# A change to a kernel

A Trainium2 kernel in Tile for eight cores. Each change is traced through the code before it is run; then its result is given, and at the end why.

## The inputs

From the reference program:

~~~python
kernel_name = 'mk_seq_postln_d1_jaxref_r4_e3fa3f'
~~~

The reference program's inputs, by name, type and shape, before any split over the cores:

~~~text
L0_attn_x: bfloat16 [4, 1024, 256]
L0_attn_w_wave: bfloat16 [256, 24]
L0_attn_b_wave: bfloat16 [24]
L0_attn_w_query: bfloat16 [256, 128]
L0_attn_b_query: bfloat16 [128]
L0_attn_key_weight: bfloat16 [16]
L0_attn_w_se1: bfloat16 [256, 64]
L0_attn_b_se1: bfloat16 [64]
L0_attn_w_se2: bfloat16 [64, 256]
L0_attn_b_se2: bfloat16 [256]
L0_attn_w_out: bfloat16 [256, 256]
L0_ffn_ln1_w: bfloat16 [256]
L0_ffn_ln1_b: bfloat16 [256]
L0_ffn_w_qkv: bfloat16 [256, 768]
L0_ffn_w_proj: bfloat16 [256, 256]
L0_ffn_ln2_w: bfloat16 [256]
L0_ffn_ln2_b: bfloat16 [256]
L0_ffn_gate_w: bfloat16 [256, 8]
L0_ffn_gate_b: bfloat16 [8]
L0_ffn_w1: bfloat16 [8, 256, 1024]
L0_ffn_w2: bfloat16 [8, 1024, 256]
~~~

## The kernel

This version passes the check below. Parts that the changes do not touch are left out, as marked.

~~~python
from contextlib import ExitStack
import numpy as np
import ml_dtypes
from concourse import bass, mybir
from concourse.libnrt import (
    PhysicalAddress,
    get_dma_mask_from_physical,
    logical_to_physical_core_id,
)
F32 = mybir.dt.float32
BF = mybir.dt.bfloat16
F16 = mybir.dt.float16
I16 = mybir.dt.int16
I32 = mybir.dt.int32
ALU = mybir.AluOpType
ACTF = mybir.ActivationFunctionType
AX = mybir.AxisListType
ET = mybir.EngineType
ALL = [list(range(8))]
MAGIC = 12582912.0
KBIG = float(2.0**100)
SHIFT = -35.0
NX = 7
NS = (8 + NX) * 64
NCH = (NS + 127) // 128
def input_shard_spec():
    return {"L0_attn_x": (("core_a", "core_b"), None, None)}
def send_to(tc, cc, sem, dst_rank, out_for, src):
    for arm in tc.SwitchCoreId([ET.Pool], n=256):
        me = arm.logical % 8
        to = dst_rank(me)
        if to is None:
            continue
        phys = logical_to_physical_core_id(arm.logical - me + to, arm.node_id_4, trn_type="TRN2")
        pa = PhysicalAddress.from_phys(phys)
        mask = get_dma_mask_from_physical(arm.pa.phys, phys)
        cc.remote_dma_fused(
            [
                bass.RemoteDMATransfer(
                    dma_engine_mask=mask,
                    srcs=[src],
                    dsts=[bass.Dst(out_for(me), rid=pa.rid, pnc=pa.pnc, write_sem=sem.sem)],
                    alu_op=bass.HOSTGEN_ALU_COPY,
                )
            ]
        )
def pair_engines():
    n = {
        bin(
            get_dma_mask_from_physical(
                logical_to_physical_core_id(r, 0, trn_type="TRN2"),
                logical_to_physical_core_id(r ^ 1, 0, trn_type="TRN2"),
            )
        ).count("1")
        for r in range(128)
    }
    assert len(n) == 1, n
    return n.pop()
def gather_arms(tc, cc, sem, every, cols, src):
    for arm in tc.SwitchCoreId([ET.Pool], n=256):
        me = arm.logical % 8
        first = logical_to_physical_core_id(arm.logical - me, arm.node_id_4, trn_type="TRN2")
        if me:
            pa = PhysicalAddress.from_phys(first)
            cc.remote_dma_fused(
                [
                    bass.RemoteDMATransfer(
                        dma_engine_mask=get_dma_mask_from_physical(arm.pa.phys, first),
# ... lines 69 to 80 left out
def kernel(tc, ins, outs):
    nc = tc.nc
    V, S, P, T, SP = nc.vector, nc.scalar, nc.gpsimd, nc.tensor, nc.sync
    out = outs[0]
    A = {k: v[tuple(slice(None) for _ in v.shape)] for k, v in ins.items()}
# ... lines 86 to 97 left out
    sg = np.concatenate([np.arange(17), -np.arange(1, 17)]).astype(np.float32)
    slot_of = lambda p: (p % 64) // 16
    e8 = np.arange(8, dtype=np.float32)
    def rep(a):
        return np.broadcast_to(np.asarray(a, np.float32).reshape(1, -1), (128, np.asarray(a).size))
    cols, tabs, at = {}, [], 4
    for nme, tab in [
        ("sg", rep(sg)),
        ("asg", rep(np.abs(sg))),
        ("tie", rep(8 - e8)),
        ("slotp", p128[:, None] + 128.0 * np.arange(NCH)[None]),
        ("nmq", -(slot_of(p128) == 1).astype(np.float32)[:, None]),
        ("nmk", -(slot_of(p128) == 2).astype(np.float32)[:, None]),
        ("mA", (p128 < 64).astype(np.float32)[:, None]),
        ("mB", (p128 >= 64).astype(np.float32)[:, None]),
        ("blk", rep(np.repeat(np.arange(NX), 8))),
        ("e64", rep(64 * e8)),
# ... lines 115 to 118 left out
    ]:
        cols[nme] = slice(at, at + tab.shape[1])
        tabs.append(tab)
        at += tab.shape[1]
    stat = np.concatenate(tabs, 1).astype(np.float32)
    cf_np = np.stack([np.concatenate([tt[h], stat], 1) for h in range(2)]).astype(np.float32)
    NCF = cf_np.shape[2]
# ... lines 126 to 139 left out
    with ExitStack() as st:
        cp = st.enter_context(tc.tile_pool(name="const", bufs=1))
        sb = st.enter_context(tc.tile_pool(name="sb", bufs=1))
        wk = st.enter_context(tc.tile_pool(name="wk", bufs=2))
        stq, sta, stb = ExitStack(), ExitStack(), ExitStack()
        pb = stb.enter_context(tc.tile_pool(name="pb", bufs=1, side="right"))
        pq = stq.enter_context(tc.tile_pool(name="pq", bufs=1, side="right"))
        pa = sta.enter_context(tc.tile_pool(name="pa", bufs=1))
        pp = st.enter_context(tc.tile_pool(name="pp", bufs=1, space=bass.MemoryType.PSUM))
        def ps(tag, dt=F32):
            w = (1024 if tag == "big" else 512) * (1 if dt == F32 else 2)
            return pp.tile([128, w], dt, name=tag, tag=tag, bufs=2)
        def ld(shape, dt, src, name, eng=None):
            t = cp.tile(shape, dt, name=name)
            (eng or SP).dma_start(out=t[:], in_=src)
            return t
        xw = pa.tile([128, 7, 256], BF, name="xw")
        def ldx(lb, eng):
            row = half * (128 * (7 - 2 * lb)) + 128 * lb
            eng.dma_start(out=xw[:, lb, :], in_=x[0, bass.ds(row, 128), :])
        dum = cp.tile([128, 1], F32, name="dum")
        V.memset(dum[:], 0.0)
        cb = ld([128, 448], BF, cb_d[:, :], "cb", S)
        idb, i2, upper, ones128 = cb[:, 0:128], cb[:, 128:192], cb[:, 192:320], cb[:, 320:448]
        wwq = cp.tile([128, 2, 152], BF, name="wwq")
        S.dma_start(out=wwq[:, :, 0:24], in_=A["L0_attn_w_wave"].rearrange("(k p) n -> p k n", p=128))
        last_w = S.dma_start(out=wwq[:, :, 24:152], in_=A["L0_attn_w_query"].rearrange("(k p) n -> p k n", p=128))
        with tc.issue_after(last_w.ins):
            S.activation(dum[:], dum[:], ACTF.Exp)
        bwq = cp.tile([1, 152], BF, name="bwq")
        S.dma_start(out=bwq[:, 0:24], in_=A["L0_attn_b_wave"].unsqueeze(0))
        S.dma_start(out=bwq[:, 24:152], in_=A["L0_attn_b_query"].unsqueeze(0))
        for lb in range(4):
            ldx(lb, SP)
        kwb = cp.tile([128, 16], BF, name="kwb")
        S.dma_start(out=kwb[:], in_=A["L0_attn_key_weight"].unsqueeze(0).partition_broadcast(128))
        cf = cp.tile([128, NCF], F32, name="cf")
        SP.dma_start(out=cf[:], in_=cf_d[bass.ds(half, 1), :, :].rearrange("a p k -> p (a k)"))
        jc = pa.tile([128, 896], F32, name="jc")
# ... lines 179 to 183 left out
        C = lambda n: cf[:, cols[n]]
# ... lines 185 to 190 left out
        vecs = cp.tile([128, 2, 8], BF, name="vecs")
# ... lines 192 to 196 left out
        ones1 = cp.tile([1, 128], BF, name="ones1")
        V.memset(ones1[:], 1.0)
        xaug = pa.tile([128, 7, 8, 33], BF, name="xaug")
        P.memset(xaug[:, :, :, 32:33], 1.0)
        wqk = cp.tile([128, 2, 2, 2, 128], BF, name="wqk")
        for lb in range(7):
            P.tensor_copy(xaug[:, lb, :, 0:32], xw[:, lb, :].rearrange("p (h d) -> p h d", h=8))
        xT = pa.tile([128, 2, 512], BF, name="xT")
        hsb = pa.tile([128, 4, 152], F32, name="hsb")
        for kk in range(4):
            pt = ps("small", BF)
            for c in range(2):
                T.transpose(pt[:, c * 128 : c * 128 + 128], xw[:, kk, c * 128 : c * 128 + 128], idb)
            V.tensor_copy(xT[:, :, kk * 128 : kk * 128 + 128], pt[:, 0:256].rearrange("p (c t) -> p c t", c=2))
            pj = ps("acc")
            for c in range(2):
                T.matmul(pj[:, 0:152], lhsT=xT[:, c, kk * 128 : kk * 128 + 128], rhs=wwq[:, c, :], start=(c == 0), stop=False)
            T.matmul(pj[:, 0:152], lhsT=ones1[:], rhs=bwq[:], start=False, stop=True)
            S.copy(hsb[:, kk, :], pj[:, 0:152])
        th0 = pa.tile([128, 4, 152], F32, name="th0")
        u = pa.tile([128, 4, 152], F32, name="u")
        for cs in (slice(0, 24), slice(24, 152)):
            S.activation(th0[:, :, cs], hsb[:, :, cs], ACTF.Tanh, scale=0.5)
            V.scalar_tensor_tensor(u[:, :, cs], th0[:, :, cs], 1.0, hsb[:, :, cs], ALU.add, ALU.mult)
        tw = pa.tile([128, 4, 24], F32, name="tw")
        S.activation(tw[:], u[:, :, 0:24], ACTF.Tanh, scale=0.25)
        S.activation(tw[:, :, 8:16], u[:, :, 8:16], ACTF.Tanh, scale=0.5)
        uq = pa.tile([128, 32, 16], F32, name="uq")
        V.tensor_tensor(
# ... lines 226 to 230 left out
        qk2 = sb.tile([128, 4, 8], F32, name="qk2")
        V.tensor_reduce(qk2[:].rearrange("p k h -> p (k h)"), uq[:], AX.X, ALU.add)
        r3 = sb.tile([128, 4, 3], F32, name="r3")
        V.tensor_reduce(r3[:].rearrange("p k g -> p (k g)"), tw[:].rearrange("p k (g h) -> p (k g) h", g=3), AX.X, ALU.add)
        sc = sb.tile([128, 12, 4], F32, name="sc")
        f, ph, dec, cc_, finv, dinv, nb, hf2, fd, fb = (sc[:, i, :] for i in range(10))
# ... lines 237 to 239 left out
        V.scalar_tensor_tensor(nb, cc_, -1.0, finv, ALU.mult, ALU.mult)
        V.tensor_scalar(hf2, finv, 0.5, None, ALU.mult)
        V.tensor_scalar(dec, r3[:, :, 2], 4.75 / 8, 5.25, ALU.mult, ALU.add)
        V.tensor_scalar(dec, dec, 0.1, None, ALU.max)
        V.reciprocal(dinv, dec)
        V.tensor_tensor(fd, f, dinv, ALU.mult)
        V.tensor_scalar(fb, f, 0.125, None, ALU.mult)
        def b8(ap):
            return ap.unsqueeze(2).broadcast_to([128, 4, 8])
        b0 = sb.tile([128, 4, 8], F32, name="b0")
        V.tensor_tensor(b0[:], qk2[:], b8(fb), ALU.mult)
        abf = sb.tile([128, 4, 8], F16, name="abf")
        V.scalar_tensor_tensor(abf[:], b0[:], -1e-12, b8(fd), ALU.add, ALU.subtract)
        pos = pa.tile([128, 4, 33], F32, name="pos")
        def b33(ap):
            return ap.unsqueeze(2).broadcast_to([128, 4, 33])
# ... lines 256 to 259 left out
        va = pa.tile([128, 4, 33], F32, name="va")
        vd = pa.tile([128, 4, 33], F32, name="vd")
        V.tensor_scalar(va[:], pos[:], 0.0, None, ALU.is_ge)
        V.scalar_tensor_tensor(vd[:], pos[:], 1024.0, va[:], ALU.is_lt, ALU.mult)
        V.scalar_tensor_tensor(va[:], vd[:], -100.0, absb, ALU.mult, ALU.add)
        nmin = sb.tile([128, 4], F32, name="nmin")
        V.tensor_reduce(nmin[:], va[:], AX.X, ALU.min)
        nneg = sb.tile([128, 4], F32, name="nneg")
        V.tensor_scalar(nneg[:], nmin[:], -1.0, -100.0, ALU.mult, ALU.add)
        tn = sb.tile([128, 4, 8], F32, name="tn")
        V.tensor_tensor(tn[:], abf[:], b8(nneg[:]), ALU.mult)
        mbf = sb.tile([128, 4, 8], F16, name="mbf")
        V.scalar_tensor_tensor(mbf[:], abf[:], -16.0, tn[:], ALU.mult, ALU.min)
        def plain_denominators():
            bb = sb.tile([128, 4, 8], F32, name="bb")
            P.tensor_tensor(bb[:], abf[:], b8(fd), ALU.add)
            nv = pa.tile([128, 4, 17], F32, name="nv")
            P.tensor_copy(nv[:, :, 0:1], vd[:, :, 0:1])
            P.tensor_tensor(nv[:, :, 1:17], vd[:, :, 1:17], vd[:, :, 17:33], ALU.add)
            zz = pa.tile([128, 32, 17], F32, name="zz")
            zp = sb.tile([128, 4, 8], F32, name="zp")
# ... lines 281 to 297 left out
        vecf = cp.tile([128, 2, 8], F32, name="vecf")
        P.tensor_copy(vecf[:, :, 0:5], vecs[:, :, 0:5])
        hb2 = cp.tile([128, 2], F32, name="hb2")
        P.tensor_scalar(hb2[:], vecf[:, :, 0], 0.5, 0.0, ALU.mult, ALU.add)
        b1f = cp.tile([64, 2], F32, name="b1f")
        P.tensor_copy(b1f[:, 0:1], bse1[:])
        P.tensor_scalar(b1f[:, 1:2], bse1[:], 0.5, 0.0, ALU.mult, ALU.add)
        gw = cp.tile([128, 2, 8], F32, name="gw")
        gb1 = cp.tile([1, 8], F32, name="gb1")
        on1f = cp.tile([1, 128], F32, name="on1f")
        x1 = sb.tile([128, 4, 256], F32, name="x1")
        xn_own = sb.tile([128, 2, 2, 2, 256], BF, name="xn_own")
        xn_rem = sb.tile([128, 2, 2, 2, 256], BF, name="xn_rem")
        vaug = sb.tile([128, 8, 16, 17], F16, name="vaug")
        qs = pq.tile([128, 2, 2, 8, 256], BF, name="qs")
        ks = pq.tile([128, 4, 8, 256], BF, name="ks")
# ... lines 314 to 326 left out
        SPLIT = [(i, c) for i in range(2) for c in range(2)]
        def proj_qk(src, pr, side, qk, hi_eng):
            pj = ps("small")
# ... lines 330 to 338 left out
            hl = wk.tile([128, 2, 512], BF, name="hl", bufs=4)
            (S.copy if hi_eng is S else V.tensor_copy)(hl[:, 0, :], pj[:, 0:512])
            V.tensor_tensor(hl[:, 1, :], pj[:, 0:512], hl[:, 0, :], ALU.subtract)
            for slot, part in enumerate((0, 0, 1) if qk else (0, 1, 0)):
                for hp in range(2):
                    rows = slice(64 * hp + 16 * slot, 64 * hp + 16 * slot + 16)
                    if qk:
                        dst = ks[rows, side * 2 + pr, :, :].rearrange("d (g c) t -> d g (c t)", c=2)
                    else:
                        dst = qs[rows, pr, hp, :, :].rearrange("d (g c) t -> d g (c t)", c=2)
                    last = SP.dma_start(out=dst, in_=hl[64 * hp : 64 * hp + 64, part, :])
            return last.ins
        def proj_v(src, pr, side, hi_eng):
            jbs = slice(side * 4 + 2 * pr, side * 4 + 2 * pr + 2)
            pv = ps("small")
            for j in range(2):
                for n, (i, c) in enumerate(SPLIT):
                    T.matmul(
                        pv[:, j * 256 : j * 256 + 256],
                        lhsT=src[:, i, c, j * 128 : j * 128 + 128],
                        rhs=wqkv[:, c, 512:768],
                        start=(j == 0 and n == 0),
                        stop=(j == 1 and n == 3),
                        skip_group_check=True,
                    )
            pvv = pv[:, 0:512].rearrange("p (j h d) -> p j h d", j=2, h=16)
            (S.copy if hi_eng is S else V.tensor_copy)(vaug[:, jbs, :, 0:16], pvv)
        def prep(kk):
            W = 128 * (4 + kk)
            mid = pa.tile([128, 896], F32, name="mid", bufs=2)
            S.activation(mid[:, :W], jc[:, :W], ACTF.Identity, scale=finv[:, kk : kk + 1], bias=nb[:, kk : kk + 1])
            s0 = pa.tile([128, 896], BF, name="s0", bufs=2)
            V.tensor_scalar(s0[:, :W], mid[:, :W], MAGIC, -MAGIC, ALU.add, ALU.add)
            V.tensor_scalar(s0[:, :W], s0[:, :W], 16.0, -16.0, ALU.min, ALU.max)
            (P if kk < 2 else V).tensor_tensor(mid[:, :W], mid[:, :W], s0[:, :W], ALU.subtract)
            n0 = pa.tile([128, 896], BF, name="n0", bufs=1)
            V.tensor_scalar(n0[:, :W].bitcast(I16), s0[:, :W].bitcast(I16), 0x7FFF, None, ALU.bitwise_and)
            V.tensor_scalar(mid[:, :W].bitcast(I32), mid[:, :W].bitcast(I32), 0x7FFFFFFF, None, ALU.bitwise_and)
            miss = pa.tile([128, 896], BF, name="miss", bufs=1)
            V.tensor_scalar(miss[:, :W], mid[:, :W], hf2[:, kk : kk + 1], 15.5 * KBIG, ALU.is_gt, ALU.mult)
            nK = pa.tile([128, 896], BF, name="nK", bufs=2)
            V.tensor_tensor(nK[:, :W], miss[:, :W], n0[:, :W], ALU.add)
            oK = pa.tile([128, 896], BF, name="oK", bufs=2)
            on_k = V.tensor_scalar(oK[:, :W], miss[:, :W], 1.0 / 15.5, 1.0, ALU.mult, ALU.add)
            i2b = i2.unsqueeze(1).broadcast_to([128, 8, 64])
            Da = pa.tile([128, 8, 64], F16, name="Da", bufs=2)
            (V if kk == 0 else P).tensor_tensor(Da[:], i2b, abf[:, kk, :].unsqueeze(2).broadcast_to([128, 8, 64]), ALU.mult)
            Dm = pa.tile([128, 8, 64], F16, name="Dm", bufs=2)
            P.tensor_tensor(Dm[:], i2b, mbf[:, kk, :].unsqueeze(2).broadcast_to([128, 8, 64]), ALU.mult)
            return nK, oK, Da, Dm, on_k.ins
        def attend_units(kk, nK, oK, Da, Dm, _, acc):
            nblk = 4 + kk
            def one(jb):
                E = pa.tile([128, 8, 128], F16, name="E", bufs=4)
                def score():
                    zps = ps("big")
                    jsl = slice(jb * 128, jb * 128 + 128)
                    for lh, rh, first in ((nK, Da, True), (oK, Dm, False)):
                        for v in range(2):
                            r = slice(64 * v, 64 * v + 64)
# ... lines 399 to 405 left out
                    S.activation(
                        E[:].rearrange("p h (v t) -> p v h t", v=2),
                        zps[:].rearrange("p (v h t) -> p v h t", v=2, h=8),
                        ACTF.Exp,
                    )
                def values():
                    for h in range(8):
                        T.matmul(
                            acc[:, h * 33 : h * 33 + 33],
                            lhsT=E[:, h, :],
                            rhs=xaug[:, jb, h, :],
                            start=(jb == 0 and h == 0),
                            stop=(jb == nblk - 1 and h == 7),
                            skip_group_check=True,
                        )
                return score, values
            return [one(jb) for jb in range(nblk)]
        def attend(kk, *pr):
            acc = ps("acc")
            for score, values in attend_units(kk, *pr, acc):
                score()
                values()
            return acc
        def finish(k0, accs, zp):
            nj = len(accs)
            F = 128 * nj
            nm = f"_{nj}"
            den = wk.tile([128, nj, 8], F32, name="den" + nm)
            on = pa.tile([128, nj, 256], F16, name="on" + nm, bufs=2)
            for j in range(nj):
                av = accs[j][:, 0:264].rearrange("p (h d) -> p h d", h=8)
                V.scalar_tensor_tensor(den[:, j, :], zp[:, k0 + j, :], 1e-8, av[:, :, 32], ALU.mult, ALU.add)
                V.reciprocal(den[:, j, :], den[:, j, :])
# ... lines 439 to 444 left out
            yield
            pt = ps("small", F16)
            for j in range(nj):
                for c in range(2):
                    o = c * F + j * 128
                    T.transpose(pt[:, o : o + 128], on[:, j, c * 128 : c * 128 + 128], id16)
            oT = pa.tile([128, 2, F], F16, name="oT" + nm, bufs=2)
            V.tensor_copy(oT[:], pt[:, 0 : 2 * F].rearrange("p (c t) -> p c t", c=2))
            yield
            p1 = ps("small")
            for c in range(2):
                T.matmul(p1[0:64, 0:F], lhsT=wse1[:, c, :], rhs=oT[:, c, :], start=(c == 0), stop=(c == 1))
            t1 = pa.tile([64, F], F32, name="t1" + nm, bufs=2)
            S.activation(t1[:], p1[0:64, 0:F], ACTF.Tanh, scale=0.5, bias=b1f[:, 1:2])
            h1 = pa.tile([64, F], F32, name="h1" + nm, bufs=2)
            V.tensor_scalar(h1[:], p1[0:64, 0:F], b1f[:, 0:1], None, ALU.add)
            s1 = pa.tile([64, F], F16, name="s1" + nm, bufs=2)
            V.scalar_tensor_tensor(s1[:], t1[:], 1.0, h1[:], ALU.add, ALU.mult)
            yield
            p2 = ps("small")
            for c in range(2):
                T.matmul(p2[:, c * F : c * F + F], lhsT=wse2[:, c * 128 : c * 128 + 128], rhs=s1[:], start=True, stop=True)
            t2 = pa.tile([128, 2, F], F32, name="t2" + nm, bufs=2)
            o2 = pa.tile([128, 2, F], F16, name="o2" + nm, bufs=2)
            for c in range(2):
                S.activation(t2[:, c, :], p2[:, c * F : c * F + F], ACTF.Tanh, scale=0.25, bias=hb2[:, c : c + 1])
                V.scalar_tensor_tensor(o2[:, c, :], t2[:, c, :], 1.0, oT[:, c, :], ALU.add, ALU.mult)
            yield
            p3 = ps("small")
            for j in range(nj):
                for c in range(2):
# ... lines 476 to 482 left out
            t3 = pa.tile([128, nj, 256], F32, name="t3" + nm, bufs=2)
            S.activation(t3[:].rearrange("p j n -> p (j n)"), p3[:, 0 : 256 * nj], ACTF.Tanh, scale=0.25)
            g3 = pa.tile([128, nj, 256], F32, name="g3" + nm, bufs=2)
            V.scalar_tensor_tensor(g3[:], t3[:], 1.0, p3[:, 0 : 256 * nj].rearrange("p (j n) -> p j n", j=nj), ALU.add, ALU.mult)
            mv = wk.tile([128, nj, 2], F32, name="mvp" + nm)
            for j in range(nj):
                V.scalar_tensor_tensor(g3[:, j, :], g3[:, j, :], 0.25, xw[:, k0 + j, :], ALU.mult, ALU.add)
                st6 = wk.tile([128, 6], F32, name="st6")
                V.bn_stats(st6[:], g3[:, j, :])
                V.bn_aggr(mv[:, j, :], st6[:])
            rs = wk.tile([128, 4, nj], F32, name="rsp" + nm)
            V.tensor_scalar(rs[:, 0, :], mv[:, :, 1], 1.0 + 1e-5, 1e-10, ALU.mult, ALU.add)
            V.tensor_scalar(rs[:, 1, :], mv[:, :, 1], 1e-5, None, ALU.add)
            P.tensor_tensor(rs[:, 2:4, :].rearrange("p a j -> p (a j)"), rs[:, 0:2, :].rearrange("p a j -> p (a j)"), eps[:, 0 : 2 * nj], ALU.pow)
            xh = wk.tile([128, nj, 256], F32, name="xhp" + nm)
# ... lines 498 to 501 left out
            yield
            pt2 = ps("small")
            for j in range(nj):
                for c in range(2):
                    o = c * F + j * 128
                    T.matmul(pt2[:, o : o + 128], lhsT=xh[:, j, c * 128 : c * 128 + 128], rhs=id32, start=True, stop=True)
            xf = wk.tile([128, 2, F], F32, name="xfp" + nm)
            pr, tl = k0 // 2, slice((k0 % 2) * 128, (k0 % 2) * 128 + F)
            V.tensor_scalar(xf[:, 0, :], pt2[:, 0:F], vecf[:, 0, 1:2], vecf[:, 0, 2:3], ALU.mult, ALU.add)
            S.activation(xf[:, 1, :], pt2[:, F : 2 * F], ACTF.Identity, scale=vecf[:, 1, 1:2], bias=vecf[:, 1, 2:3])
            for c in range(2):
                V.tensor_copy(xn_own[:, pr, 0, c, tl], xf[:, c, :])
                V.tensor_tensor(xn_own[:, pr, 1, c, tl], xf[:, c, :], xn_own[:, pr, 0, c, tl], ALU.subtract)
        def run(g):
            for _ in g:
                pass
        def send_piece(p):
            send_to(tc, cc1, cc1.sems[p], lambda me: me ^ 1, lambda me: xn_rem[:, p].rearrange("p i c t -> p (i c t)"), xn_own[:, p].rearrange("p i c t -> p (i c t)"))
        pr = prep(0)
        acc0 = attend(0, *pr)
        pr = prep(1)
        acc1 = attend(1, *pr)
        with tc.issue_after(pr[4]):
            zp = plain_denominators()
        P.memset(vaug[:, :, :, 16:17], 1.0)
        pr2 = prep(2)
        pr3 = prep(3)
# ... lines 529 to 539 left out
        ones32 = cp.tile([128, 128], F32, name="ones32")
        P.memset(ones32[:], 1.0)
        gwf = cp.tile([128, 2, 8], F32, name="gwf")
        gwc = cp.tile([128, 2, 8], F32, name="gwc")
        for c in range(2):
            P.tensor_scalar(gwf[:, c, :], gw[:, c, :], vecf[:, c, 3:4], 0.0, ALU.mult, ALU.add)
            P.tensor_scalar(gwc[:, c, :], gw[:, c, :], vecf[:, c, 4:5], 0.0, ALU.mult, ALU.add)
        c12 = cp.tile([128, 16], F32, name="c12")
        def gate_consts():
            pc12 = ps("small")
            for c in range(2):
                T.matmul(pc12[:, 0:8], lhsT=ones32[:], rhs=gwf[:, c, :], start=(c == 0), stop=(c == 1))
            for c in range(2):
                T.matmul(pc12[:, 8:16], lhsT=ones32[:], rhs=gwc[:, c, :], start=(c == 0), stop=False)
            T.matmul(pc12[:, 8:16], lhsT=on1f[:], rhs=gb1[:], start=False, stop=True)
            V.tensor_copy(c12[:], pc12[:, 0:16])
        y16 = sb.tile([128, 4, 256], F16, name="y16")
        s12 = sb.tile([128, 4, 256], F32, name="s12")
        xb2 = sb.tile([128, 4, 256], BF, name="xb2")
        lg = sb.tile([128, 4, 8], F32, name="lg")
        oh = sb.tile([128, 4, 8], BF, name="oh")
        def unit(acc, it, piece, hh, j, first, last):
            jb = 2 * piece + j
            pe = pb.tile([128, 8, 128], BF, name="pe", bufs=4)
            def score():
                sps = ps("big")
                for g4 in range(4):
                    T.matmul(
                        sps[:, g4 * 256 : g4 * 256 + 256],
                        lhsT=ks[:, piece, hh * 4 + g4, j * 128 : j * 128 + 128],
                        rhs=qs[:, it // 2, :, hh * 4 + g4, (it % 2) * 128 : (it % 2) * 128 + 128],
                        start=True,
                        stop=True,
                    )
                last_exp[:] = [S.activation(pe[:].rearrange("p h n -> p (h n)"), sps[:], ACTF.Exp, scale=0.25).ins]
            def values():
                for h8 in range(8):
                    h = hh * 8 + h8
                    T.matmul(
                        acc[:, h * 17 : h * 17 + 17],
                        lhsT=pe[:, h8, :],
                        rhs=vaug[:, jb, h, :],
                        start=(first and h8 == 0),
                        stop=(last and h8 == 7),
                        skip_group_check=True,
                    )
            return score, values
        def units_of(acc, it, pieces, first, last):
            l = [(p, hh, j) for p in pieces for hh in range(2) for j in range(2)]
            return [unit(acc, it, p, hh, j, first and n == 0, last and n == len(l) - 1) for n, (p, hh, j) in enumerate(l)]
        def normalise(acc, it):
            av = acc[:, 0:272].rearrange("p (h d) -> p h d", h=16)
            rd = wk.tile([128, 16], F32, name="rd")
            V.reciprocal(rd[:], av[:, :, 16])
            V.tensor_tensor(
                y16[:, it, :].rearrange("p (h d) -> p h d", h=16),
                av[:, :, 0:16],
                rd[:].unsqueeze(2).broadcast_to([128, 16, 16]),
                ALU.mult,
            )
        def gate(it):
            pt = ps("small", F16)
            for c in range(2):
                T.transpose(pt[:, c * 128 : c * 128 + 128], y16[:, it, c * 128 : c * 128 + 128], id16)
            yT = wk.tile([128, 2, 128], F16, name="yT")
            V.tensor_copy(yT[:], pt[:, 0:256].rearrange("p (c t) -> p c t", c=2))
            yield
            p4 = ps("small")
            for c in range(2):
                T.matmul(p4[:, 0:256], lhsT=yT[:, c, :], rhs=wproj[:, c, :], start=(c == 0), stop=(c == 1))
            x2 = wk.tile([128, 256], F32, name="x2")
            V.tensor_tensor(x2[:], p4[:, 0:256], x1[:, it, :], ALU.add)
            yield
            pt2 = ps("small")
            for c in range(2):
                T.matmul(pt2[:, c * 128 : c * 128 + 128], lhsT=x2[:, c * 128 : c * 128 + 128], rhs=id32, start=True, stop=True)
            st6 = wk.tile([128, 6], F32, name="st6")
            V.bn_stats(st6[:], x2[:])
            mv = wk.tile([128, 2], F32, name="mv")
            V.bn_aggr(mv[:], st6[:])
            rs = wk.tile([128, 4], F32, name="rs")
            V.tensor_scalar(rs[:, 0:1], mv[:, 1:2], 1e-5, None, ALU.add)
            P.tensor_tensor(rs[:, 1:2], rs[:, 0:1], eps[:, 0:1], ALU.pow)
            xf = wk.tile([128, 2, 128], F32, name="xf")
            V.tensor_copy(xf[:], pt2[:, 0:256].rearrange("p (c t) -> p c t", c=2))
            V.tensor_scalar(rs[:, 2:3], mv[:, 0:1], -1.0, None, ALU.mult)
            P.tensor_scalar(xb2[:, it, :], x2[:], mv[:, 0:1], rs[:, 1:2], ALU.subtract, ALU.mult)
            P.tensor_tensor(s12[:, it, :], x2[:], x1[:, it, :], ALU.add)
            yield
            pl = ps("small")
            for c in range(2):
                T.matmul(pl[:, 0:8], lhsT=xf[:, c, :], rhs=gwf[:, c, :], start=(c == 0), stop=(c == 1))
            lt = wk.tile([128, 8], F32, name="lt")
            V.scalar_tensor_tensor(lt[:], c12[:, 0:8], rs[:, 2:3], pl[:, 0:8], ALU.mult, ALU.add)
            V.scalar_tensor_tensor(lg[:, it, :], lt[:], rs[:, 1:2], c12[:, 8:16], ALU.mult, ALU.add)
            mx = wk.tile([128, 2], F32, name="mx")
            V.tensor_reduce(mx[:, 0:1], lg[:, it, :], AX.X, ALU.max)
            key = wk.tile([128, 8], F32, name="key")
            V.scalar_tensor_tensor(key[:], lg[:, it, :], mx[:, 0:1], C("tie"), ALU.is_equal, ALU.mult)
            V.tensor_reduce(mx[:, 1:2], key[:], AX.X, ALU.max)
            V.tensor_scalar(oh[:, it, :], key[:], mx[:, 1:2], None, ALU.is_equal)
        w12, last_q, last_exp = [], [], []
        def late_loads():
# ... lines 643 to 645 left out
            pw = st.enter_context(tc.tile_pool(name="pw", bufs=1))
            w1t = pw.tile([128, 8 * 2 * 1024], BF, name="w1t")
            w2t = pw.tile([128, 8 * 8 * 256], BF, name="w2t")
            w12.extend((w1t, w2t))
            with tc.issue_after(last_q[0]):
                for e in range(8):
                    SP.dma_start(
# ... lines 653 to 659 left out
        def last_k():
            cc1.wait_inc(cc1.sems[1], pair_engines(), acquire=[xn_rem[:, 1]])
            proj_qk(xn_rem[:, 1], 1, 1, 1, V)
        def mark(g, after=None):
            done = []
            def step():
                if not done and next(g, 0) == 0:
                    done.append(1)
                    if after:
                        after()
            return step
        class Pipe:
            def __init__(self):
                self.behind, self.n = [], 0
            def go(self, units, at):
                for n, u in enumerate(units):
                    score, values = u
                    score()
                    self.behind.append(values)
                    if len(self.behind) > 2:
                        self.behind.pop(0)()
                    for f in at.get(n, ()):
                        f()
            def flush(self):
                while self.behind:
                    self.behind.pop(0)()
        with tc.manual_schedule(engines={ET.PE}):
            pipe = Pipe()
            f01 = finish(0, (acc0, acc1), zp)
            next(f01)
            s01 = mark(f01, lambda: send_piece(0))
            acc2 = ps("acc")
            pipe.go(attend_units(2, *pr2, acc2), {0: [s01], 1: [s01], 3: [s01], 5: [s01]})
            acc3 = ps("acc")
            pipe.go(attend_units(3, *pr3, acc3), {3: [s01], 6: [gate_consts]})
            pipe.flush()
            f23 = finish(2, (acc2, acc3), zp)
            next(f23)
            s23 = mark(f23, lambda: send_piece(1))
            proj_qk(xn_own[:, 0], 0, 0, 1, S)
            proj_qk(xn_own[:, 0], 0, 0, 0, S)
            s23()
            proj_v(xn_own[:, 0], 0, 0, S)
            s23()
            s23()
            cc1.wait_inc(cc1.sems[0], pair_engines(), acquire=[xn_rem[:, 0]])
            proj_qk(xn_rem[:, 0], 0, 1, 1, S)
            s23()
            proj_v(xn_rem[:, 0], 0, 1, V)
            accs = [ps("acc"), ps("acc")]
            l = [u for n, p in enumerate((0, 2)) for it in range(2) for u in units_of(accs[it], it, (p,), n == 0, False)]
            pipe.go(
                l,
                {
                    3: [s23],
                    7: [lambda: proj_qk(xn_own[:, 1], 1, 0, 1, V)],
                    8: [lambda: proj_v(xn_own[:, 1], 1, 0, V)],
                    12: [last_k],
                    13: [lambda: proj_v(xn_rem[:, 1], 1, 1, V)],
                    14: [lambda: last_q.append(proj_qk(xn_own[:, 1], 1, 0, 0, V))],
                    15: [late_loads],
                },
            )
            l = [u for n, p in enumerate((1, 3)) for it in range(2) for u in units_of(accs[it], it, (p,), False, n == 1)]
            pipe.go(l, {})
            steps = []
            for it in range(2, 4):
                acc = ps("acc") if it == 3 else None
                at = {}
                if it == 2:
                    pipe.flush()
                    for i in range(2):
                        normalise(accs[i], i)
                    acc = ps("acc")
                    g0, g1 = gate(0), gate(1)
                    for k, g in ((1, g0), (3, g0), (5, g0), (8, g0), (9, g0), (2, g1), (4, g1), (6, g1), (10, g1), (11, g1)):
                        at.setdefault(k, []).append(mark(g))
                else:
                    g2 = gate(2)
                    for k in (4, 6, 8, 11, 12):
                        at.setdefault(k, []).append(mark(g2))
                    at.setdefault(1, []).insert(0, lambda a=prev: normalise(a, 2))
                pipe.go(units_of(acc, it, (0, 2, 1, 3), True, True), at)
                prev = acc
            pipe.flush()
            normalise(prev, 3)
            run(gate(3))
        w1t, w2t = w12
        stq.close()
        stb.close()
        pc = st.enter_context(tc.tile_pool(name="pc", bufs=1, side="right"))
        every = pc.tile([128, 7, 1024], BF, name="every")
        P.memset(every[:].rearrange("p r n -> p (r n)").bitcast(F32), 0.0)
        last_cc = ExitStack()
        cc2 = last_cc.enter_context(tc.collective(replica_groups=ALL, shared_outs=[every[:]], sems=3))
        passed2 = cc2.remote_sem_update_broadcast(cc2.sems[2]).ins
        with tc.issue_after(last_exp[0]):
            S.activation(dum[:], dum[:], ACTF.Gelu_apprx_tanh)
        moe = ps("big")
        for it in range(4):
            T.matmul(
                moe[:, it * 256 : it * 256 + 256],
                lhsT=id32,
                rhs=s12[:, it, :],
                start=(it % 2 == 0),
                stop=False,
                skip_group_check=True,
            )
        rk = ps("small")
        for it in range(4):
            for k2 in range(it):
                T.matmul(rk[:, it * 8 : it * 8 + 8], lhsT=ones128, rhs=oh[:, k2, :], start=(k2 == 0), stop=False)
            T.matmul(rk[:, it * 8 : it * 8 + 8], lhsT=upper, rhs=oh[:, it, :], start=(it == 0), stop=True)
        for k2 in range(4):
            T.matmul(rk[:, 32:40], lhsT=ones128, rhs=oh[:, k2, :], start=(k2 == 0), stop=(k2 == 3))
        cnt = pc.tile([128, 5, 8], F32, name="cnt")
        nbk, incl, corr, tmp8, tmpb = (cnt[:, i, :] for i in range(5))
        V.tensor_scalar(nbk, rk[:, 32:40], -32.5, 1.0 / 64, ALU.add, ALU.mult)
        V.tensor_scalar(nbk, nbk, MAGIC, -MAGIC, ALU.add, ALU.add)
        V.tensor_scalar(nbk, nbk, 0.0, None, ALU.max)
        src = nbk
        for sft, dst in ((1, tmp8), (2, tmpb), (4, incl)):
            V.tensor_copy(dst[:, 0:sft], src[:, 0:sft])
            V.tensor_tensor(dst[:, sft:8], src[:, sft:8], src[:, 0 : 8 - sft], ALU.add)
            src = dst
        V.tensor_tensor(corr, incl, nbk, ALU.subtract)
        V.scalar_tensor_tensor(corr, corr, 64.0, C("xc"), ALU.mult, ALU.add)
        be8 = pc.tile([128, NX, 8], F32, name="be8")
        V.tensor_tensor(be8[:], C("blk").rearrange("p (b e) -> p b e", e=8), incl.unsqueeze(1).broadcast_to([128, NX, 8]), ALU.is_ge)
        be = pc.tile([128, NX], F32, name="be")
        V.tensor_reduce(be[:], be8[:], AX.X, ALU.add)
        bei = pc.tile([128, NX], I32, name="bei")
        V.tensor_scalar(bei[:], be[:], 7.0, None, ALU.min)
        rkv = rk[:, 0:32].rearrange("p (k e) -> p k e", k=4)
        slo = pc.tile([128, 4, 8], F32, name="slo")
        sl2 = pc.tile([128, 4, 8], F32, name="sl2")
        V.scalar_tensor_tensor(slo[:], rkv, 63.5, corr.unsqueeze(1).broadcast_to([128, 4, 8]), ALU.is_gt, ALU.mult)
        V.tensor_tensor(sl2[:], rkv, C("e64").unsqueeze(1).broadcast_to([128, 4, 8]), ALU.add)
        V.tensor_tensor(slo[:], slo[:], sl2[:], ALU.add)
        V.tensor_tensor(slo[:], slo[:], oh[:], ALU.mult)
        slot = pc.tile([128, 4], F32, name="slot")
        V.tensor_reduce(slot[:], slo[:], AX.X, ALU.add)
        pm = pc.tile([128, 4, NS], BF, name="pm")
        for it in range(4):
            V.tensor_scalar(pm[:, it, :], slot_i, slot[:, it : it + 1], None, ALU.is_equal)
        sbp = ps("small")
        for it in range(4):
            ds = pc.tile([128, 128], F16, name="ds", bufs=2)
            V.tensor_scalar(ds[:], id16, slot[:, it : it + 1], None, ALU.mult)
            T.matmul(sbp[:, it * 128 : it * 128 + 128], lhsT=ones16, rhs=ds[:], start=True, stop=True)
        slb = pc.tile([128, 512], F16, name="slb")
        slb_on = V.tensor_copy(slb[:], sbp[:]).ins
        def stage(b):
            ev = V.value_load(bei[0:1, b - 8 : b - 7], min_val=0, max_val=7)
            w1x = pc.tile([128, 2048], BF, name="w1x", bufs=4)
            w2x = pc.tile([128, 2048], BF, name="w2x", bufs=4)
            V.tensor_copy(w1x[:], w1t[:, bass.ds(ev * 2048, 2048)])
            V.tensor_copy(w2x[:], w2t[:, bass.ds(ev * 2048, 2048)])
            return w1x, w2x
        xs = pc.tile([128, 2, NS], BF, name="xs")
        for b0_ in range(0, NS, 512):
            n = min(512, NS - b0_)
            for c in range(2):
                pj = ps("acc")
                for it in range(4):
                    T.matmul(pj[:, 0:n], lhsT=xb2[:, it, c * 128 : c * 128 + 128], rhs=pm[:, it, b0_ : b0_ + n], start=(it == 0), stop=(it == 3))
                if c:
                    S.activation(xs[:, c, b0_ : b0_ + n], pj[:, 0:n], ACTF.Identity, scale=vecf[:, c, 3:4], bias=vecf[:, c, 4:5])
                else:
                    V.tensor_scalar(xs[:, c, b0_ : b0_ + n], pj[:, 0:n], vecf[:, c, 3:4], vecf[:, c, 4:5], ALU.mult, ALU.add)
        staged = []
        for ch2 in range(NCH):
            blocks = [b for b in (2 * ch2, 2 * ch2 + 1) if b < 8 + NX]
            with tc.issue_after(slb_on):
                for b in range(8 + len(staged), min(8 + NX, 12 if ch2 < 5 else 2 * ch2 + 4)):
                    staged.append(stage(b))
            nt = 64 * len(blocks)
            yt = ps("acc")
            ytv = yt[:, 0:256].rearrange("p (c t) -> p c t", c=2)
            for bi, b in enumerate(blocks):
                if b < 8:
                    w1b, w2b = w1t[:, b * 2048 : b * 2048 + 2048], w2t[:, b * 2048 : b * 2048 + 2048]
                else:
                    w1x, w2x = staged[b - 8]
                    w1b, w2b = w1x[:], w2x[:]
                hps = ps("small")
                for m in range(8):
                    for c in range(2):
# ... lines 848 to 854 left out
                hT = pc.tile([128, 8, 64], BF, name="hT", bufs=3)
                S.activation(hT[:].rearrange("p m t -> p (m t)"), hps[:], ACTF.Gelu_apprx_tanh)
                for c in range(2):
                    for m in range(8):
# ... lines 859 to 865 left out
            yb = pc.tile([128, 2, 128], BF, name="yb", bufs=2)
            V.tensor_copy(yb[:, :, 0:nt], ytv[:, :, 0:nt])
            ytp = ps("acc", BF)
            for c in range(2):
                T.transpose(ytp[0:nt, c * 128 : c * 128 + 128], yb[:, c, 0:nt], idb)
            ys = pc.tile([128, 256], BF, name="ys", bufs=2)
            V.tensor_copy(ys[0:nt, :], ytp[0:nt, 0:256])
            ptm = pc.tile([128, 512], BF, name="ptm", bufs=2)
            V.tensor_scalar(ptm[:], slb[:], C("slotp")[:, ch2 : ch2 + 1], None, ALU.is_equal)
            for it in range(4):
                T.matmul(
# ... lines 877 to 879 left out
                    start=False,
                    stop=(ch2 == NCH - 1 and it % 2 == 1),
                    skip_group_check=True,
                )
        fin = pc.tile([128, 4, 256], BF, name="fin")
        mv4 = pc.tile([128, 4, 2], F32, name="mv4")
        rs4 = pc.tile([128, 2, 3, 2], F32, name="rs4")
        for h in range(2):
            for it in (2 * h, 2 * h + 1):
                st6 = wk.tile([128, 6], F32, name="st6")
                V.bn_stats(st6[:], moe[:, it * 256 : it * 256 + 256])
                V.bn_aggr(mv4[:, it, :], st6[:])
            V.tensor_scalar(rs4[:, h, 0, :], mv4[:, 2 * h : 2 * h + 2, 1], 1e-5, None, ALU.add)
            P.tensor_tensor(rs4[:, h, 1, :], rs4[:, h, 0, :], eps[:, 0:2], ALU.pow)
        for h in range(2):
            V.scalar_tensor_tensor(rs4[:, h, 2, :], mv4[:, 2 * h : 2 * h + 2, 0], -1.0, rs4[:, h, 1, :], ALU.mult, ALU.mult)
            for j in range(2):
                it = 2 * h + j
                src, scale, bias = moe[:, it * 256 : it * 256 + 256], rs4[:, h, 1, j : j + 1], rs4[:, h, 2, j : j + 1]
                if j:
                    S.activation(fin[:, it, :], src, ACTF.Identity, scale=scale, bias=bias)
                else:
                    V.tensor_scalar(fin[:, it, :], src, scale, bias, ALU.mult, ALU.add)
        for h in range(2):
            gather_arms(
# ... lines 905 to 924 left out
~~~

## The check

Each version is built for the chip and then run in the instruction-level simulator with its race detector on. The run must end, and the outputs must be finite and agree with the reference within bounds. A version can fail by a data race, a semaphore race, a deadlock, NaN or inf, wrong values, a read of memory that it has not written, or a refusal by the build. The simulator fills memory that was never written with NaN and refuses most reads of bytes that still belong to an earlier tile. Tile gives a tile its slot at its first write; tiles of one tag take their slots in the order in which the code first writes them, while other ready work may be reordered; a deadlock over slots is found when the kernel is built. The race detector takes semaphore waits and drains, with what follows from them, as order. Queue order serves between TensorE's matmuls and transposes, except in the row-tile case below; on another engine it does not order a compute instruction's write after an earlier compute instruction's read, whatever the distance. It also counts as data races, when nothing orders them, two engines on one PSUM bank and 32-partition quadrant, reads included; two matmuls from different row tiles of one tiling mode into one bank and quadrant; and two Pool instructions in which different Q7 cores both read or both write the same 16 partitions, the cores being counted from each operand's start partition. A wait on an engine's compute instruction covers its earlier compute instructions. Most reads of SBUF or PSUM bytes last written under another tensor's name are refused, padding included.

## Change 1, to the kernel above

~~~diff
--- before.py
+++ after.py
@@ -20,6 +20,7 @@
 MAGIC = 12582912.0
 KBIG = float(2.0**100)
 SHIFT = -35.0
+ZMIN, ZMAX = 1e-25, 1e30
 NX = 7
 NS = (8 + NX) * 64
 NCH = (NS + 127) // 128
@@ -587,6 +588,12 @@
         def units_of(acc, it, pieces, first, last):
             l = [(p, hh, j) for p in pieces for hh in range(2) for j in range(2)]
             return [unit(acc, it, p, hh, j, first and n == 0, last and n == len(l) - 1) for n, (p, hh, j) in enumerate(l)]
+        okf = sb.tile([128, 4, 16], BF, name="okf")
+        def in_range(acc, it):
+            z = acc[:, 0:272].rearrange("p (h d) -> p h d", h=16)[:, :, 16]
+            ok1 = wk.tile([128, 16], F32, name="ok1")
+            V.tensor_scalar(ok1[:], z, ZMIN, None, ALU.is_gt)
+            V.scalar_tensor_tensor(okf[:, it, :], z, ZMAX, ok1[:], ALU.is_lt, ALU.mult)
         def normalise(acc, it):
             av = acc[:, 0:272].rearrange("p (h d) -> p h d", h=16)
             rd = wk.tile([128, 16], F32, name="rd")
@@ -730,6 +737,7 @@
                     pipe.flush()
                     for i in range(2):
                         normalise(accs[i], i)
+                        in_range(accs[i], i)
                     acc = ps("acc")
                     g0, g1 = gate(0), gate(1)
                     for k, g in ((1, g0), (3, g0), (5, g0), (8, g0), (9, g0), (2, g1), (4, g1), (6, g1), (10, g1), (11, g1)):
@@ -738,12 +746,54 @@
                     g2 = gate(2)
                     for k in (4, 6, 8, 11, 12):
                         at.setdefault(k, []).append(mark(g2))
-                    at.setdefault(1, []).insert(0, lambda a=prev: normalise(a, 2))
+                    at.setdefault(1, []).insert(0, lambda a=prev: (normalise(a, 2), in_range(a, 2)))
                 pipe.go(units_of(acc, it, (0, 2, 1, 3), True, True), at)
                 prev = acc
             pipe.flush()
             normalise(prev, 3)
+            in_range(prev, 3)
+            okp = ps("small")
+            T.matmul(okp[:, 0:64], lhsT=ones128, rhs=okf[:].rearrange("p k h -> p (k h)"), start=True, stop=True)
+            oki = cp.tile([1, 1], I32, name="oki")
+            V.tensor_reduce(oki[:], okp[0:1, 0:64], AX.X, ALU.add)
             run(gate(3))
+        def exact_softmax(it):
+            acc = ps("acc")
+            for h in range(16):
+                sps = ps("big")
+                for p in range(4):
+                    T.matmul(
+                        sps[:, p * 256 : p * 256 + 256],
+                        lhsT=qs[:, it // 2, h % 2, h // 2, (it % 2) * 128 : (it % 2) * 128 + 128],
+                        rhs=ks[:, p, h // 2, :],
+                        start=True,
+                        stop=True,
+                    )
+                mx = wk.tile([128, 2], F32, name="mx")
+                V.tensor_reduce(mx[:, 0:1], sps[:], AX.X, ALU.max)
+                V.tensor_scalar(mx[:, 1:2], mx[:, 0:1], -0.25, None, ALU.mult)
+                pe = pb.tile([128, 8, 128], BF, name="pe", bufs=4)
+                S.activation(pe[:].rearrange("p j n -> p (j n)"), sps[:], ACTF.Exp, scale=0.25, bias=mx[:, 1:2])
+                pt = ps("small", BF)
+                for jb in range(8):
+                    T.transpose(pt[:, jb * 128 : jb * 128 + 128], pe[:, jb, :], idb)
+                peT = pb.tile([128, 8, 128], BF, name="pe", bufs=4)
+                V.tensor_copy(peT[:].rearrange("p j n -> p (j n)"), pt[:])
+                for jb in range(8):
+                    T.matmul(
+                        acc[:, h * 17 : h * 17 + 17],
+                        lhsT=peT[:, jb, :],
+                        rhs=vaug[:, jb, h, :],
+                        start=(h == 0 and jb == 0),
+                        stop=(h == 15 and jb == 7),
+                        skip_group_check=True,
+                    )
+            normalise(acc, it)
+            run(gate(it))
+        n_ok = nc.values_load(oki[0:1, 0:1], engines=[ET.PE, ET.Activation, ET.DVE, ET.Pool], min_val=0, max_val=8192)
+        with tc.If(n_ok < 8192):
+            for it in range(4):
+                exact_softmax(it)
         w1t, w2t = w12
         stq.close()
         stb.close()
~~~

### Trace

1. The diff, hunk by hunk.
   - Constants `ZMIN, ZMAX = 1e-25, 1e30`.
   - `okf` [128,4,16] BF in `sb`, and `in_range`: VectorE reads column 16 of each head in an `acc` PSUM tile and writes `ok1` (new `wk` tag) and `okf[:, it, :]`.
   - Calls to `in_range` after each `normalise`: rows 0, 1, 2 (in a lambda) and 3.
   - `okp` (tag `small`): one matmul with `ones128`, then a reduce into `oki` [1,1] I32 in `cp`.
   - `exact_softmax`: tags `acc`, `big`, `small`, `mx`, and `pe` (used twice per head). It reads `qs`, `ks`, `vaug` and writes `y16`, then runs `gate` again.
   - `values_load` on four engines and a `tc.If(n_ok < 8192)` around four calls.

2. The new reads of `acc`. `acc[:, 0:272]` viewed as 16 by 17 gives `z` = columns 16, 33, ..., 271, the same elements as `rd`'s source `av[:, :, 16]`. The matmuls of `values()` wrote them under the same tile. For rows 0 and 1 both calls come before `acc = ps("acc")`. For row 2, PE may already write row 3's `acc`. Could that share a bank with the read? Tag `acc` has two slots of one bank each, and row 2's tile is live until `in_range(a, 2)` ends, so row 3 is in the other slot. `normalise` and `in_range` are both on VectorE. One PSUM input each: the second instruction has `z` in PSUM and `ok1` in SBUF, and the Trainium skill's PSUM page allows at most one PSUM tensor input. That is legal.

3. The value of the flag. For an in-range `z`, `ok1` = 1, and `(z < ZMAX) * ok1` = 1. BF holds 1 exactly. `okf` is 4 × 16 = 64 columns, each row written before the matmul: it = 0, 1, 2 and 3. `ones128` times `okf` gives 128 in each of 64 columns of `okp`; 64 × 128 = 8192, exact in fp32 and int32. So `n_ok < 8192` is true exactly when some row is out of range, and `max_val=8192` admits the normal value. `ones128` is `cb[:, 320:448]`, read already as ones by the `rk` counts.

4. The reduce into I32. `V.tensor_reduce(oki[:], okp[0:1, 0:64], AX.X, ALU.add)` writes an integer from fp32 PSUM input. Might the builder refuse an add whose output is not F32? The printed add reduces (`qk2`, `r3`, `be`, `slot`) all write F32, and `bei` gets its I32 through `tensor_scalar`. So no printed line shows this form accepted. The engine computes in fp32 and converts on output; the sum is exact, and I32 is a 4-byte type, not a narrow float. The Trainium skill does not say that the build refuses it. This remains the least supported operand of the diff.

5. PE order inside `manual_schedule`. `okp`'s matmul stands after `in_range(prev, 3)` and before `run(gate(3))`. It waits for VectorE's `okf` write, which waits on `acc` flushed by `pipe.flush()` earlier in PE order. Is there a cycle over `small` slots? `gate(2)` is stepped at 4, 6, 8, 11, 12, five steps against four yields, so it has ended by unit 12 of 16. `okp` takes a slot, frees it after the reduce, and `gate(3)`'s `pt` takes the other. No cycle.

6. `exact_softmax` indices. In the passing score, `sps` columns are `g4*256 + hp*128 + t` and `pe` index h8 = 2*g4 + hp, with h = hh*8 + h8. Hence hh*4 + g4 = h // 2 and hp = h % 2, as the new lhsT and rhs use. For h = 0: `qs[:, 0, 0, 0, 0:128]`; h = 7: hp 1, group 3; h = 15: hp 1, group 7. `ks[:, p, h // 2, :]` is 256 keys, four pieces give 1024 columns; key chunk jb = 2p + j, which agrees with `jb = 2 * piece + j` for `vaug`. The contraction swaps operands, so out is [query, key].

7. `exact_softmax` numerics and flags. p = 0 and 1 fill the first bank of `sps`, 2 and 3 the second. Each has `start=True`; the second start clears bits, not data, and nothing accumulates, so the columns survive. `mx[:, 1:2]` = -0.25 max, and exp(0.25 s - 0.25 max) is at most 1. The PE transposes write `pt`, `ps("small", BF)`: 1024 BF = 2 KiB, one bank, eight blocks of 128. `acc` starts at h = 0, jb = 0; later heads find clear bits and overwrite first, then add across jb. Groups are consecutive on PE in disjoint columns.

8. Slots. `pe` has four slots; `pe` and `peT` have the same shape and tag, two per head. For h = 0 slots 0 and 1, h = 1 slots 2 and 3, h = 2 waits for `pe` of h = 0, freed by its transposes. `big` alternates between two slots, freed by the reduce and the Exp. `mx` shares the `wk` tag with `gate`'s `mx`, same shape, two slots; each is released by its last reader within the head. Nothing holds two and waits for a third. `pq` and `pb` are closed only after the `If` (`stq.close()`, `stb.close()`), so `qs`, `ks` and `pe` slots are still theirs.

9. The branch. The body uses PE, Activation, DVE and Pool, the four engines of `values_load`; `gate`, `normalise` and the scores issue no DMA, so SP has no work in it. Could increments inside an untaken body leave a later wait short? The block is scheduled as one unit and its waits are generated, none by hand; no `cc1` or `cc2` line is inside. Whether cores disagree on the branch does not matter, for no collective is inside it. `last_exp[0]` still names an activation issued before the `If`, and its later edge is on ScalarE's own queue, in order.

10. Which arm runs. The softmax of the passing kernel, which subtracts no row maximum, gives finite, correct rows on this input; its denominators sum 1024 exponentials, and falling below 1e-25 or above 1e30 would need exponents, the constant `SHIFT` included, near -65 or 62. If a row did so, the branch would recompute `y16`, `xb2`, `s12`, `lg` and `oh` for all four tiles, with the same values apart from rounding. Later readers follow the block.

11. Space. `okf` is 128 B, `ok1` two times 64 B, `oki` 4 B per partition before padding: small growth.

12. Weighing. Every new write precedes its reads, under its own name; indices and flags agree with the existing path. The riskiest new access is the read of row 2's `acc` while PE writes row 3's, closed by the two-slot `acc` tag. Beyond that, the I32 add reduce and the builder's handling of the `If` are not decided by any printed line; a refusal by the build is the likeliest way to fail. A pass is forecast.

Verdict before the run: it passes the check (chance of passing: 64 in 100).

### Result

The version was refused by the build.

~~~text
ValueError: Not accumulating in float32! This might be a precision bug. Fix or silence `with nc.allow_low_precision(reason=...):`
~~~

## Trying a fix

Step 4 named the fault: `V.tensor_reduce(oki[:], okp[0:1, 0:64], AX.X, ALU.add)` adds into an I32 tile, and the build's message wants float32 accumulation. The repair here is to sum in F32 and convert afterwards. The other printed add reduces already write F32 tiles.

~~~diff
--- before.py
+++ after.py
@@ -756,5 +756,7 @@
             T.matmul(okp[:, 0:64], lhsT=ones128, rhs=okf[:].rearrange("p k h -> p (k h)"), start=True, stop=True)
             oki = cp.tile([1, 1], I32, name="oki")
-            V.tensor_reduce(oki[:], okp[0:1, 0:64], AX.X, ALU.add)
+            okn = cp.tile([1, 1], F32, name="okn")
+            V.tensor_reduce(okn[:], okp[0:1, 0:64], AX.X, ALU.add)
+            V.tensor_copy(oki[:], okn[:])
             run(gate(3))
         def exact_softmax(it):
~~~

The sum now lands in F32 `okn`, and 8192 converts exactly to I32 in the copy, so the threshold keeps its meaning. The cost is one small tile in `cp`. The refusal stopped the build before `values_load` and the `tc.If` body were reached; engine coverage of the branch, slots inside it or its scheduling may hide a second fault. That is the main risk. Chance of passing: 62 in 100.

The patched version passed the check.

The run confirms that with the sum in F32 `okn` and a copy into I32 `oki` the build accepts the kernel and the check passes; the patched version was not run on a chip. The patch cures the fault for the check and gives up nothing of the change. A pass does not show that the body of the `tc.If` ran, since by step 10 no row should be out of range.

## Why change 1 failed

The builder's message asks that an add reduction accumulate in float32. The patch changes only the tile in which the same sum lands, and the build then accepts it, so the build judges this by the dtype of the reduction's output, not by the size of the values. Before the change, the printed add reductions all wrote F32 tiles, and `bei` got its I32 through a separate `tensor_scalar`. The sum itself was exact, so the patch corrects no numerical error.

On a chip. The build refuses this version, so no program exists and nothing reaches a chip.

The trace in hindsight. Step 4 met the deciding line but left it undecided. It relied on the sum being exact and on I32 being "a 4-byte type, not a narrow float", so exactness of the values and element width were assumed to matter; the check goes by the output dtype of an accumulating operator.

The printed evidence pointed the other way. The passing kernel needs an integer for each extra block's expert index and still reduces into F32 `be` first, then converts with `V.tensor_scalar(bei[:], be[:], 7.0, None, ALU.min)`. The patched version has the same shape: an F32 sum, then a conversion.

Step 12 did call a build refusal the likeliest failure, yet forecast a pass. Step 3's count of 8192 was right, and the patched version keeps it. Step 5 miscounted: `gate` has three yields, not four, so `gate(2)` ends at its fourth step, at unit 11, and the fifth does nothing; its finding of no cycle does not depend on this.

To carry over. When a change adds a `tensor_reduce` with `ALU.add`, check that its output tile is float32, whatever the size of the values; an int32 output is refused by the build even where the sum is exact, unless the check is silenced as the message says.
